# A change to a kernel

A Trainium2 kernel in raw Bass. Each change is traced through the code before it is run; then its result is given, and at the end why.

## The inputs

From the reference program:

~~~python
kernel_name = 'mk_adaln_d1_jaxref_r4_b06c38'
~~~

The reference program's inputs, by name, type and shape:

~~~text
L0_attn_x: float32 [1, 2048, 512]
L0_attn_w_qkv: float32 [512, 1536]
L0_attn_b_qkv: float32 [1536]
L0_attn_w_out: float32 [512, 512]
L0_attn_b_out: float32 [512]
L0_ffn_gate_up_packed: int32 [2816, 64]
L0_ffn_gate_up_scales: float16 [4, 2816]
L0_ffn_down_packed: int32 [512, 176]
L0_ffn_down_scales: float16 [11, 512]
L0_c: float32 [1, 512]
L0_wmod: float32 [512, 3072]
~~~

## The kernel

This version passes the check below. Parts that the changes do not touch are left out, as marked.

~~~python
from contextlib import ExitStack
import concourse.bass as bass
from concourse import mybir
P = 128
S, D, H = 2048, 512, 16
HD = D // H
KT = D // P
C = 512
TC = C // P
NC = S // C
ST = S // P
HG = P // HD
NG = H // HG
NI = 1408
IT = NI // P
GU = 2 * NI
WG = 16
NIB = 8
DN = IT * D // NG
# ... lines 20 to 24 left out
DOWN_SCALE = 2.0 ** 14
SA, CA, GA, SB, CB, GB = range(6)
F32, F32R = mybir.dt.float32, mybir.dt.float32r
F16, BF16, I32 = mybir.dt.float16, mybir.dt.bfloat16, mybir.dt.int32
# ... lines 29 to 31 left out
def attention_and_feed_forward(nc, io, keep):
# ... lines 33 to 36 left out
    PW = PC // PIECES
# ... lines 38 to 41 left out
    START = {(g, c): ROUND.index((g, c, 0)) for g in range(NG) for c in range(NC)}
# ... lines 43 to 51 left out
        first, end = (0, START[0, 3] - 3) if g == 0 else (START[g - 1, 3] - 2, START[g, 3] - 2)
# ... lines 53 to 84 left out
    def bank_width(c, t, b):
        return (t + 1) * P if b == c else C
# ... lines 87 to 101 stand in the diff
    QS = 4
    with ExitStack() as ctx:
        def sb(name, offset, shape, dt=F32):
            return nc.alloc_sbuf_tensor_at(name, shape, dt, offset=HOME + offset)
        def sem(name):
            return ctx.enter_context(nc.semaphore(name))
        q_st = [sb("q_st0", 0, [P, HG, S], F16), sb("q_st1", 69632, [P, HG, S], F16)]
        k_st = [sb("k_st0", 187008, [P, HG, S], F16), sb("k_st1", 86016, [P, HG, S], F16)]
        v_g = [sb("v_g0", 16384, [P, ST, P]), sb("v_g1", 102400, [P, ST, P])]
        w_gu_all = sb("w_gu", 24576, [P, KT * GU], F16)
        w_dn_all = sb("w_dn", 47104, [P, IT * D], F32R)
# ... lines 113 to 121 left out
        gate_rows = sb("gate_rows", 203392, [P, 2, D])
# ... lines 123 to 134 left out
        rstd = sb("rstd_c", 210784, [P, 2, TC])
        sq = sb("sq", 210816, [P, TC])
        rms = sb("rms", 210848, [P, 2, TC])
        folded = sb("folded", -64, [P, C // HD])
        wo_hi = sb("wo_hi", 0, [P, KT, D], F32R)
# ... lines 140 to 150 stand in the diff
        h1 = sb("h1", 108544, [P, 2, C])
        h1_hi = sb("h1_hi", 112640, [P, HB, C], F32R)
        h1_lo = sb("h1_lo", 118784, [P, HB, C], F32R)
        squares = sb("squares", 124928, [P, D])
# ... lines 155 to 176 left out
        w_gu = w_gu_all[:, :].rearrange("p (k n) -> p k n", k=KT)
        w_dn = w_dn_all[:, :].rearrange("p (t o) -> p t o", t=IT)
        sc_gu = sc[:, :].rearrange("p (o k) -> p o k", k=KT)
# ... lines 180 to 189 left out
        acc_ps = [acc0, acc1, acc2, acc3]
# ... lines 191 to 196 left out
        qkv_silu_done = sem("silu_done")
# ... lines 198 to 276 left out
        lo_loaded = [sem(f"lo_loaded{n}") for n in range(len(LO_PARTS))]
        consts_c = sem("consts_c")
        scaled = sem("scaled")
# ... lines 280 to 287 stand in the diff
        bias_added = sem("bias_added")
# ... lines 289 to 292 left out
        sd_done = sem("sd_done_c")
        rstd_done = sem("rstd_done_c")
        xn_done = sem("xn_done_c")
        tp_done = sem("tp_done_c")
        ht_done = sem("ht_done_c")
        h_hi_done = sem("h_hi_done_c")
        h_lo_done = sem("h_lo_done_c")
        a_ready = sem("a_ready")
        a_read = sem("a_read")
        d_ready = sem("d_ready")
        d_read = sem("d_read")
        silu_done = sem("silu_done_c")
        h1_done = sem("h1_done")
# ... lines 306 to 313 stand in the diff
        normed = sem("normed")
        out_ready = sem("out_ready")
        last_row_out = sem("last_row_out")
        last_h1_done = sem("last_h1_done")
        last_h1_lo_done = sem("last_h1_lo_done")
# ... lines 319 to 334 stand in the diff
            sp.dma_start(shift[:, :], io["shifts"]).then_inc(shift_loaded, 16)
            def projections():
                for started in (*qk_out, *v_out):
                    sp.sem_inc(started, 1)
                def load_first(i):
                    cols = slice(i * C, (i + 1) * C)
# ... lines 341 to 354 left out
                def load_x(i):
                    sp.dma_start(qkv_xs[:, :, :], io["x"][bass.ds(i * C, C), :]
                                 .rearrange("(t p) d -> p t d", p=P)).then_inc(qkv_x_loaded, 16)
# ... lines 358 to 396 left out
            def spread(n):
# ... lines 398 to 401 left out
                sp.dma_start(recip[:, :],
# ... lines 403 to 432 stand in the diff
                    sp.dma_start(wo_stage[:, :, :], io["w_out"].rearrange("k p d -> p k d")).then_inc(wo_loaded, 16)
                    load_x(0)
                if at == Y0_AT:
                    sp.wait_ge(wo_split, 3 * KT)
                    sp.wait_ge(y_out[0], 8 * LAST * NC + 16)
                    load_y(0)
                for (g, c), start in START.items():
                    if at == start + STEPS[c] + FOLD:
                        fold(g * NC + c)
# ... lines 442 to 455 stand in the diff
            for started in (h1_done, h1_lo_done):
                pool.sem_inc(started, 1)
            pool.sem_inc(down_lo_done, 1)
# ... lines 459 to 462 left out
            def values(n):
                return code[:, n % 2, :].bitcast(F16).rearrange("p (w h) -> p w h", h=2)[:, :, 1]
            def down_count(n):
                return n // (2 * PIECES) * (2 * DOWN_PIECES) + n % (2 * PIECES)
            def unpack(n):
                g, p = PIECE_ORDER[n]
                pool.wait_ge(masked, n + 1)
                nc.gpsimd.tensor_tensor(w_gu_all[:, g * GU + p * PW:g * GU + (p + 1) * PW], values(n),
                                        full_scale[:, :].to_broadcast([P, PW]), ALU.mult).then_inc(decoded, 1)
            def unpack_down(n):
# ... lines 473 to 481 left out
                high = w_dn_all[:, at:at + PW]
# ... lines 483 to 499 left out
            def send(n):
                pool.wait_ge(y_done, n + 2)
                g, c = divmod(n, NC)
                pool.dma_start(io["y_cols"][g * P:(g + 1) * P, c * C:(c + 1) * C], y[:, c % 2, :])\
                    .then_inc(y_out[n % 2], 16)
            def gate_out_weights(k):
# ... lines 506 to 508 left out
                nc.gpsimd.tensor_tensor(wo_stage[:, k, :], wo_stage[:, k, :], gate_rows[:, 0, :], ALU.mult)\
                  .then_inc(wo_split, 1)
                pool.wait_ge(wo_split, 3 * k + 1)
                nc.gpsimd.tensor_copy(wo_hi[:, k, :], wo_stage[:, k, :]).then_inc(wo_split, 1)
# ... lines 513 to 550 stand in the diff
                nc.gpsimd.memset(qkv_eps[:, :], EPS).then_inc(const_done, 1)
# ... lines 552 to 573 left out
            for at in range(len(ROUND)):
                for (g, c), start in START.items():
                    if at == start + STEPS[c] + SEND:
                        send(g * NC + c)
# ... lines 578 to 583 left out
                        unpack(n)
# ... lines 585 to 601 stand in the diff
            act.sem_inc(y_copied, 1)
            act.sem_inc(sums_copied, 1)
            act.sem_inc(a_read, 1)
            entry = [0]
            def rows(g, c):
                act.wait_ge(sc_ready, entry[0] + 1)
                for j in range(HG):
                    nc.scalar.copy(q_st[g % 2][ROWM:ROWM + 1, j, c * C:(c + 1) * C],
# ... lines 610 to 619 left out
            def copy_out(g, c):
# ... lines 621 to 624 left out
                nc.scalar.copy(y[:, c % 2, :], y_ps[:, :]).then_inc(y_copied, 1)
                if n:
                    act.wait_ge(sums_out, 16 * n)
                nc.scalar.copy(sums_sb[:, :], sum_ps[:, :]).then_inc(sums_copied, 1)
            def deviation(i):
                act.wait_ge(mv_done, i * TC + TC)
                nc.scalar.activation(rstd[:, 0, :], mv[:, :, 1], ACT.Sqrt, bias=eps[:, 0:1]).then_inc(sd_done, 1)
            def modulate(i, f):
                act.wait_ge(tp_done, i * KT + f + 1)
# ... lines 634 to 702 stand in the diff
                if n == 6:
# ... lines 704 to 711 left out
            def projections():
                act.sem_inc(qk_evac, 2)
                act.sem_inc(qkv_ht_done, 1)
# ... lines 715 to 723 left out
                nc.scalar.activation(c_row[:, :], c_row[:, :], ACT.Silu).then_inc(qkv_silu_done, 1)
                nc.scalar.preload_act_table(ACT.Sqrt)
                def deviation(i):
                    act.wait_ge(qkv_mv_done, i * TC + TC)
                    nc.scalar.activation(qkv_rstd[:, 0, :], qkv_mv[:, :, 1], ACT.Sqrt, bias=qkv_eps[:, :]).then_inc(qkv_sd_done, 1)
                def modulate(i, tiles=range(KT)):
                    for f in tiles:
                        act.wait_ge(qkv_tp_done, i * KT + f + 2)
                        act.wait_ge(qkv_h_lo_done, i * KT + 1)
                        nc.scalar.activation(qkv_ht[:, f, :], tp[f][:, :], ACT.Identity, bias=mods[:, SA, f:f + 1],
                                             scale=mods[:, CA, f:f + 1]).then_inc(qkv_ht_done, 1)
# ... lines 735 to 747 left out
                def chunk(i, more):
                    for n in range(QK):
# ... lines 750 to 756 left out
                        nc.scalar.activation(qf[:, n % 2, :], qk_ps[n % 2][:, :], ACT.Identity,
                                             bias=bias_qk[:, n:n + 1],
                                             scale=HD ** -0.5 if n < KT else 1.0).then_inc(qk_evac, 1)
# ... lines 760 to 782 left out
            deviation(0)
            copy_out(LAST, NC - 1)
# ... lines 785 to 794 stand in the diff
                nc.scalar.activation(squares[:, :], acc_ps[t][:, :], ACT.Square,
                                     accum_out=sq[:, t:t + 1]).then_inc(rows_squared, 1)
                act.wait_ge(rows_squared, (NC - 1) * TC + t + 1)
                nc.scalar.activation(rms[:, 0, t:t + 1], sq[:, t:t + 1], ACT.Sqrt, bias=eps[:, 1:2],
                                     scale=DOWN_SCALE ** 2 / D).then_inc(rms_done, 1)
        @block.vector
        def _(dve):
            nc.vector.memset(ones[:, :], 1.0).then_inc(consts, 1)
            dve.sem_inc(mx_free, MX0 + XR)
            for started in (y_done, x1_done):
                dve.sem_inc(started, 1)
            dve.sem_inc(decoded, 2)
            dve.sem_inc(d_read, DB)
# ... lines 808 to 832 left out
            def invert_sums(n):
                dve.wait_ge(folded_loaded, 16 * (n + 1))
                nc.vector.reciprocal(folded[:, :], folded[:, :]).then_inc(recip_done, 1)
            def scale_heads(n):
                dve.wait_ge(recip_loaded, 16 * (n + 1))
                dve.wait_ge(y_copied, n + 2)
                nc.vector.tensor_tensor(y[:, n % NC % 2, :], y[:, n % NC % 2, :], recip[:, :], ALU.mult).then_inc(y_done, 1)
# ... lines 840 to 847 left out
            def split_y(i, t):
                if t == 0:
                    dve.wait_ge(y_loaded, i * 16 + 16)
                dve.wait_ge(prod_ready, i * TC + max(0, t - 1) + 1)
                cols = slice(t * P, (t + 1) * P)
                nc.vector.tensor_copy(y_hi[:, t % 2, :, :], xy[:, :, cols]).then_inc(y_hi_done, 1)
                dve.wait_ge(y_hi_done, i * TC + t + 1)
                nc.vector.tensor_tensor(y_lo[:, t % 2, :, :], xy[:, :, cols], y_hi[:, t % 2, :, :].bitcast(F32),
                                        ALU.subtract).then_inc(y_lo_done, 1)
            def residual(i, t):
                dve.wait_ge(prod_ready, i * TC + t + 2)
                dve.wait_ge(bias_added, i * TC + t + 1)
                nc.vector.tensor_tensor(row_tile(i, t), row_tile(i, t), front_bank(i, t)[:, :], ALU.add)\
                  .then_inc(x1_done, 1)
            def statistics(i, t):
                dve.wait_ge(x1_done, i * TC + t + 2)
                dve.sem_inc(rows_seen, 1)
                nc.vector.bn_stats(stats[:, t, :], row_tile(i, t)).then_inc(stats_done, 1)
# ... lines 866 to 916 stand in the diff
                for t in range(TC):
# ... lines 918 to 960 stand in the diff
                dve.sem_inc(qk_lo_done, 1)
                def statistics(i, t):
                    if i == 0:
                        dve.wait_ge(x0_loaded[t], 16)
                    elif t == 0:
                        dve.wait_ge(qkv_x_loaded, i * 16)
                    nc.vector.bn_stats(qkv_stats[:, t, :], qkv_xs[:, t, :]).then_inc(qkv_stats_done, 1)
                    dve.wait_ge(qkv_stats_done, i * TC + t + 1)
                    dve.sem_inc(stats_seen, 1)
                    nc.vector.bn_aggr(qkv_mv[:, t, :], qkv_stats[:, t, :]).then_inc(qkv_mv_done, 1)
                def normalize(i):
                    dve.wait_ge(qkv_sd_done, i + 1)
                    nc.vector.reciprocal(qkv_rstd[:, 1, :], qkv_rstd[:, 0, :]).then_inc(qkv_rstd_done, 1)
                    dve.wait_ge(qkv_rstd_done, i + 1)
                    dve.wait_ge(qkv_tp_done, i * KT + 1)
                    for t in range(TC):
                        nc.vector.tensor_scalar(qkv_xn[:, t, :], qkv_xs[:, t, :], qkv_mv[:, t, 0:1], qkv_rstd[:, 1, t:t + 1],
                                                ALU.subtract, ALU.mult).then_inc(qkv_xn_done, 1)
                def split_h(i, tiles=range(KT)):
                    if i > 1:
                        dve.wait_ge(qk_ready, (i - 1) * QK + 1)
                        dve.wait_ge(v_ready, (i - 1) * TC + 1)
                    for f in tiles:
                        dve.wait_ge(qkv_ht_done, i * KT + f + 2)
                        nc.vector.tensor_copy(qkv_h_hi[:, i % 2, f, :], qkv_ht[:, f, :]).then_inc(qkv_h_hi_done, 1)
                        dve.wait_ge(qkv_h_hi_done, i * KT + f + 1)
                        nc.vector.tensor_tensor(qkv_h_lo[:, i % 2, f, :], qkv_ht[:, f, :], qkv_h_hi[:, i % 2, f, :].bitcast(F32),
                                                ALU.subtract).then_inc(qkv_h_lo_done, 1)
# ... lines 989 to 1068 left out
            for at in range(len(ROUND)):
# ... lines 1070 to 1074 left out
                for part in range(KT):
                    a, b = len(todo) * part // KT, len(todo) * (part + 1) // KT
                    maxima(todo[a:b])
                    for (g, c), start in START.items():
                        if at == start + STEPS[c] + TURN and part == 0:
                            invert_sums(g * NC + c)
                        if at == start + STEPS[c] + SCALE and part == 0:
                            scale_heads(g * NC + c)
                    for n in PIECES_AT[at] if part % 2 == 0 else []:
                        decode(n, part // 2)
                if at in FRONT_AT:
                    t = FRONT_AT[at]
                    if t + 2 < TC:
# ... lines 1088 to 1100 stand in the diff
        def _(pe):
            pe.sem_inc(step_done, NSTEP + PR)
            pe.sem_inc(prod_ready, 1)
# ... lines 1104 to 1184 left out
            def sums(at):
# ... lines 1186 to 1189 left out
                for j in range(HG):
                    last = nc.tensor.matmul(sum_ps[j * HD:(j + 1) * HD, a:C], ones[:, :],
                                            prob[:, at % PR, j, a:C], start=(k == 0), stop=(k == STEPS[c] - 1),
# ... lines 1193 to 1199 stand in the diff
                    elif t == TC - 1:
                        pe.wait_ge(x1_done, 2)
                elif t:
                    pe.wait_ge(x1_done, i * TC + t + 1)
                pe.wait_ge(y_lo_done, i * TC + t + 1)
# ... lines 1205 to 1209 left out
            def transposes(i, f):
# ... lines 1211 to 1213 left out
                elif turn_bank(i, f) is f_ps:
                    pe.wait_ge(ht_done, i * KT + f)
# ... lines 1216 to 1272 stand in the diff
                pe.sem_inc(qk_ready, 1)
                pe.sem_inc(v_ready, 1)
# ... lines 1275 to 1282 left out
                def project(i, kind, n):
                    if i == 0:
                        pe.wait_ge(w_lo_done, slices_needed(kind, n))
# ... lines 1286 to 1289 left out
                    for f in range(KT):
                        if (kind, n) == UNITS[0]:
                            pe.wait_ge(qkv_h_lo_done, i * KT + f + 2)
                        if kind == "qk":
                            cols = slice(n * P, (n + 1) * P)
# ... lines 1295 to 1349 left out
            for f in range(KT):
# ... lines 1351 to 1360 stand in the diff
            return ctx.enter_context(nc.sbuf_tensor(name, shape, dt))
        keep = {
            "ident": sb("ident", [P, P]), "ident16": sb("ident16", [P, P], F16), "identb": sb("identb", [P, P], BF16),
# ... lines 1364 to 1366 left out
        io["w_dn_lo"] = nc.dram_tensor("w_dn_lo", [P, IT * D], F32R, kind="Internal").ap()
        for name, shape, dt in (("qk_parts", [2 * KT, 2, P, S], F16), ("v_rows", [S, D], F32), ("y_cols", [D, S], F32),
                                ("gate_row", [2, D], F32),
                                ("sums_row", [HG, C], F32), ("recip_row", [HG, C], F32)):
            io[name] = nc.dram_tensor(name, shape, dt, kind="Internal").ap()
        attention_and_feed_forward(nc, io, keep)
def kernel(L0_attn_x, L0_attn_w_qkv, L0_attn_b_qkv, L0_attn_w_out, L0_attn_b_out, L0_ffn_gate_up_packed,
# ... lines 1374 to 1382 left out
    gu = a["L0_ffn_gate_up_packed"][gu_order].T.reshape(KT, WG, GU)
    dn = a["L0_ffn_down_packed"][fo].T.reshape(IT, WG, D).transpose(1, 0, 2).reshape(WG, NG, DN).transpose(1, 0, 2)
# ... lines 1385 to 1402 left out
    io = {k: nc.dram_tensor(f"in_{k}", v.shape, mybir.dt.from_np(v.dtype), kind="ExternalInput").ap()
          for k, v in arrays.items()}
    io["out"] = nc.dram_tensor("out_0", (S, D), F32, kind="ExternalOutput").ap()
# ... lines 1406 to 1410 left out
~~~

## The check

Each version is built for the chip and then run in the instruction-level simulator with its race detector on. The run must end, and the outputs must be finite and agree with the reference within bounds. A version can fail by a data race, a semaphore race, a deadlock, NaN or inf, wrong values, a read of memory that it has not written, or a refusal by the build. The simulator fills memory that was never written with NaN and refuses most reads of bytes that still belong to an earlier tile.

## Change 1, to the kernel above

~~~diff
--- before.py
+++ after.py
@@ -87,15 +87,22 @@
     LAG = 2
     HB = LAG + 1
     DB = 2
-    NA, ND = IT * 2, IT * 2 * (KT - 1)
     TILE = [("gu", 0, 1), ("dn", 0), ("gu", 1, 1), ("slot", 0), ("gu", 0, 2), ("gu", 0, 0), ("dn", 1), ("gu", 1, 2),
             ("slot", 1), ("gu", 0, 3), ("gu", 1, 0), ("dn", 2), ("gu", 1, 3), ("dn", 3)]
-    TAIL_AT = {(1, 0): 0, (1, 1): 1, (2, 0): 2, (2, 1): 3}
-    PROD_AT = {(5, 0): 0, (5, 1): 1, (6, 0): 2, (6, 1): 3}
-    NORM_AT = 7
-    TP_AT = {(8, 1): 0, (9, 0): 1, (9, 1): 2, (10, 0): 3}
-    def d_place(o, s, k):
-        return (o * (KT - 1) + k - 1) * 2 + s
+    ACC_AT = {(1, 1): 0, (1, 2): 1, (2, 0): 2}
+    TAIL_AT = {(2, 1): 0, (2, 2): 1, (3, 1): 2, (3, 2): 3}
+    SPLIT_Y_AT = {(2, 1): 0, (2, 2): 1}
+    PROD_AT = {(3, 0): 0, (3, 1): 1, (4, 0): 2, (4, 1): 3}
+    ROOTS_AT = (5, 1)
+    NORM_AT = {(6, 1): (0, 1), (6, 2): (2, 3)}
+    TAIL_NORM_AT = {(6, 3): 0, (7, 1): 1, (7, 2): 2, (7, 3): 3}
+    TP_AT = {(7, 0): 0, (7, 1): 1, (8, 0): 2, (8, 1): 3}
+    SPLIT_H_AT = {(8, 1): 0, (8, 2): 1, (9, 1): 2, (9, 2): 3}
+    BIAS_ROWS_AT = {1: (0, 1), 2: (2, 3)}
+    FINISH_AT = {8: (0, 1), 9: (2, 3)}
+    NT = NC * IT
+    def d_place(n, s, k):
+        return n * (KT - 1) * 2 + (k - 1) * 2 + s
     LO_PARTS = ((0, 2), (2, 5), (5, IT))
     HOME = 18432
     QK = 2 * KT
@@ -140,11 +147,12 @@
         wo_lo = sb("wo_lo", 8192, [P, KT, D], F32R)
         wo_stage = sb("wo_stage", 16384, [P, KT, D])
         xy = sb("xy", 16384, [P, KT, C])
-        x1 = sb("x1", 187008, [P, 2 * TC, D])
+        x1 = [sb("x1_0", 187008, [P, TC, D]), sb("x1_1", 195200, [P, TC, D]), sb("x1_2", 135168, [P, TC, D])]
         y_hi = sb("y_hi", 165888, [P, 2, KT, P], F32R)
         y_lo = sb("y_lo", 169984, [P, 2, KT, P], F32R)
-        h_hi = sb("h_hi_c", 174080, [P, KT, C], F16)
-        h_lo = sb("h_lo_c", 178176, [P, KT, C], F16)
+        h_hi = [sb("h_hi_c0", 174080, [P, KT, C], F16), sb("h_hi_c1", 126976, [P, KT, C], F16)]
+        h_lo = [sb("h_lo_c0", 178176, [P, KT, C], F16), sb("h_lo_c1", 131072, [P, KT, C], F16)]
+        rows_out = sb("rows_out", 143360, [P, TC, D])
         w_dn_lo = sb("w_dn_lo_sb", 69632, [P, IT, D], F32R)
         ht = sb("ht_c", 92160, [P, KT, C])
         gu = sb("gu", 100352, [P, 2, 2, C])
@@ -280,8 +288,6 @@
         gab_done = sem("gab_done")
         y_loaded = sem("y_loaded")
         x_loaded = sem("x_loaded_c")
-        xy_free = sem("xy_free")
-        x_free = sem("x_free")
         y_hi_done = sem("y_hi_done")
         y_lo_done = sem("y_lo_done")
         prod_ready = sem("prod_ready")
@@ -306,8 +312,7 @@
         h1_hi_done = sem("h1_hi_done")
         h1_lo_done = sem("h1_lo_done")
         acc_ready = sem("acc_ready")
-        acc_by_act = sem("acc_by_act")
-        acc_by_dve = sem("acc_by_dve")
+        acc_copied = sem("acc_copied")
         rows_squared = sem("rows_squared")
         rms_done = sem("rms_done")
         rms_inv = sem("rms_inv")
@@ -319,16 +324,14 @@
         out_sent = sem("out_sent")
         block = ctx.enter_context(nc.Block())
         FIRST_BANKS = (f_ps, acc_ps[2], acc_ps[3], acc_ps[1])
-        def is_last_tile(i, o):
-            return isinstance(i, int) and (i, o) == (NC - 1, IT - 1)
+        def is_last_tile(n):
+            return n == NT - 1
         def front_bank(i, t):
-            return FIRST_BANKS[t % (TC - 1)] if isinstance(i, int) and i == 0 else f_ps
+            return FIRST_BANKS[t % (TC - 1)] if i == 0 else f_ps
         def turn_bank(i, f):
-            return FIRST_BANKS[f] if isinstance(i, int) and i == 0 else f_ps
-        def x1_rows(i, t, n=1):
-            return x1[:, bass.ds((i & 1) * TC + t, n), :]
+            return FIRST_BANKS[f] if i == 0 else f_ps
         def row_tile(i, t):
-            return x1_rows(i, t).rearrange("p a d -> p (a d)")
+            return x1[i % 3][:, t, :]
         @block.sync
         def _(sp):
             sp.dma_start(k_st[0][ROWM:ROWM + 1, :, :], io["minus_unit"]).then_inc(units_loaded[0], 16)
@@ -403,30 +406,19 @@
                              io["recip_row"].rearrange("j (a e) -> j a e", a=1).to_broadcast([HG, HD, C]))\
                   .then_inc(recip_loaded, 16)
             def load_y(i):
-                sp.dma_start(xy[:, :, :], io["y_cols"][:, bass.ds(i * C, C)]
+                sp.wait_ge(tp_done, i * KT)
+                sp.dma_start(xy[:, :, :], io["y_cols"][:, i * C:(i + 1) * C]
                              .rearrange("(f p) s -> p f s", p=P)).then_inc(y_loaded, 16)
             def load_x(i):
-                sp.dma_start(x1_rows(i, 0, TC), io["x"][bass.ds(i * C, C), :]
+                sp.dma_start(x1[i % 3][:, :, :], io["x"][i * C:(i + 1) * C, :]
                              .rearrange("(t p) d -> p t d", p=P)).then_inc(x_loaded, 16)
-            def tail(i, last=False):
+            def tail(i):
                 for t in range(TC):
-                    if last and t == TC - 1:
+                    if (i, t) == (NC - 1, TC - 1):
                         sp.wait_ge(last_row_out, 1)
                     else:
                         sp.wait_ge(out_ready, i * TC + t + 1)
-                    sp.dma_start(io["out"][bass.ds(i * C + t * P, P), :], ht[:, t, :]).then_inc(out_sent, 16)
-            def chunk(i, first, last):
-                if not last:
-                    sp.wait_ge(tp_done, i * KT + KT)
-                    sp.wait_ge(y_loaded, i * 16 + 16)
-                    sp.sem_inc(xy_free, 1)
-                    load_y(i + 1)
-                if not first:
-                    tail(i - 1)
-                if not last:
-                    sp.wait_ge(x_loaded, i * 16 + 16)
-                    sp.sem_inc(x_free, 1)
-                    load_x(i + 1)
+                    sp.dma_start(io["out"][i * C + t * P:i * C + (t + 1) * P, :], rows_out[:, t, :]).then_inc(out_sent, 16)
             for at in range(len(ROUND) + FOLD + 1):
                 if at == START[LAST, 0]:
                     sp.wait_ge(step_done, LAST * NSTEP + NSTEP + PR)
@@ -442,14 +434,20 @@
                     if at == start + STEPS[c] + SPREAD:
                         spread(g * NC + c)
             sp.wait_ge(y_out[1], 8 * LAST * NC + 16)
-            chunk(0, True, False)
+            load_y(1)
+            for i in range(1, 3):
+                load_x(i)
             spread(NG * NC - 1)
             for n in range(2):
                 sp.wait_ge(y_out[n], 8 * NG * NC)
-            with sp.Fori(1, NC - 1) as i:
-                chunk(i, False, False)
-            chunk(NC - 1, False, True)
-            tail(NC - 1, True)
+            for i in range(NC):
+                if i + 2 < NC:
+                    load_y(i + 2)
+                if i:
+                    tail(i - 1)
+                if i == 1:
+                    load_x(i + 2)
+            tail(NC - 1)
             sp.wait_ge(out_sent, 16 * NC * TC)
         @block.gpsimd
         def _(pool):
@@ -513,38 +511,42 @@
                 pool.wait_ge(wo_split, 3 * k + 2)
                 nc.gpsimd.tensor_tensor(wo_lo[:, k, :], wo_stage[:, k, :], wo_hi[:, k, :].bitcast(F32),
                                         ALU.subtract).then_inc(wo_split, 1)
-            def add_bias(i):
-                pool.wait_ge(gab_done, 1)
-                pool.wait_ge(x_loaded, i * 16 + 16)
-                for t in range(TC):
+            def add_bias(i, tiles):
+                if 0 in tiles:
+                    pool.wait_ge(gab_done, 1)
+                    pool.wait_ge(x_loaded, i * 16 + 16)
+                for t in tiles:
                     nc.gpsimd.tensor_tensor(row_tile(i, t), row_tile(i, t), gab[:, :], ALU.add)\
                       .then_inc(bias_added, 1)
-            def hidden(i, o):
-                pool.wait_ge(silu_done, i * IT + o + 1)
-                pool.wait_ge(d_read, i * ND + DB + d_place(o, 1, KT - 1) + 1)
-                nc.gpsimd.tensor_tensor(h1[:, o % 2, :], h1[:, o % 2, :], gu[:, o % 2, 1, :], ALU.mult)\
+            def hidden(n):
+                pool.wait_ge(silu_done, n + 1)
+                pool.wait_ge(d_read, DB + d_place(n, 1, KT - 1) + 1)
+                nc.gpsimd.tensor_tensor(h1[:, n % 2, :], h1[:, n % 2, :], gu[:, n % 2, 1, :], ALU.mult)\
                   .then_inc(h1_done, 1)
-            def low(i, o):
-                pool.wait_ge(h1_hi_done, i * IT + o + 1)
-                nc.gpsimd.tensor_tensor(h1_lo[:, o % HB, :], h1[:, o % 2, :], h1_hi[:, o % HB, :].bitcast(F32),
+            def low(n):
+                pool.wait_ge(h1_hi_done, n + 1)
+                nc.gpsimd.tensor_tensor(h1_lo[:, n % HB, :], h1[:, n % 2, :], h1_hi[:, n % HB, :].bitcast(F32),
                                         ALU.subtract).then_inc(h1_lo_done, 1)
-            def finish(i, tiles=range(TC)):
+            def finish(i, tiles):
                 for t in tiles:
                     pool.wait_ge(normed, i * TC + t + 1)
-                    nc.gpsimd.tensor_tensor(ht[:, t, :], ht[:, t, :], row_tile(i, t), ALU.add).then_inc(out_ready, 1)
+                    nc.gpsimd.tensor_tensor(rows_out[:, t, :], rows_out[:, t, :], row_tile(i, t), ALU.add)\
+                      .then_inc(out_ready, 1)
             OVER = [n for n in range(NG * NC - NC, NG * NC) if START[LAST, n % NC] + STEPS[n % NC] + SEND >= len(ROUND)]
-            def chunk(i, first, last):
-                for o in range(IT + 1):
-                    if o >= 1 and not (last and o == IT):
-                        hidden(i, o - 1)
-                        low(i, o - 1)
-                    if not first and o == 3:
-                        finish(i - 1)
-                    if not last and o == 4:
-                        add_bias(i + 1)
-                    if first and o == 9:
-                        for n in OVER:
-                            send(n)
+            def feed_forward():
+                for n in range(NT):
+                    i, o = divmod(n, IT)
+                    if n:
+                        hidden(n - 1)
+                        low(n - 1)
+                    if i < NC - 1:
+                        add_bias(i + 1, BIAS_ROWS_AT.get(o, ()))
+                    if i:
+                        finish(i - 1, FINISH_AT.get(o, ()))
+                    elif o == 7:
+                        for y_n in OVER:
+                            send(y_n)
+                finish(NC - 1, range(TC - 1))
             def masks():
                 ident, ident16, identb = keep["ident"], keep["ident16"], keep["identb"]
                 mask_qk, mask_kq = keep["mask_qk"], keep["mask_kq"]
@@ -585,17 +587,13 @@
                 if at in WO_AT:
                     gate_out_weights(WO_AT[at])
                 if at == BIAS_AT:
-                    add_bias(0)
+                    add_bias(0, range(TC))
             pool.wait_ge(step_done, NG * NSTEP + NSTEP + PR)
             pool.wait_ge(down_out, 16 * NG * DOWN_PIECES)
             for (a, b), loaded in zip(LO_PARTS, lo_loaded):
                 pool.dma_start(w_dn_lo[:, a:b, :], io["w_dn_lo"].rearrange("p (t o) -> p t o", t=IT)[:, a:b, :])\
                   .then_inc(loaded, 16)
-            chunk(0, True, False)
-            with pool.Fori(1, NC - 1) as i:
-                chunk(i, False, False)
-            chunk(NC - 1, False, True)
-            finish(NC - 1, range(TC - 1))
+            feed_forward()
         @block.scalar
         def _(act):
             act.sem_inc(prob_ready, 1)
@@ -634,69 +632,69 @@
                 nc.scalar.activation(ht[:, f, :], turn_bank(i, f)[:, :], ACT.Identity,
                                      bias=keep["ffn_mod"][:, 0, f:f + 1],
                                      scale=keep["ffn_mod"][:, 1, f:f + 1]).then_inc(ht_done, 1)
-            def first_sum(i, o, s):
-                act.wait_ge(h1_done, i * IT + max(0, o - 1) + 1)
-                act.wait_ge(a_ready, i * NA + 2 * o + s + 1)
-                nc.scalar.activation(gu[:, o % 2, s, :], a_ps[:, :], ACT.Copy,
-                                     scale=sc_gu[:, s * IT + o, 0:1]).then_inc(a_read, 1)
-            def silu(i, o):
-                act.wait_ge(d_read, i * ND + DB + d_place(o, 0, KT - 1) + 1)
-                act.wait_ge(h1_lo_done, i * IT + max(0, o - 1) + 1)
-                nc.scalar.activation(h1[:, o % 2, :], gu[:, o % 2, 0, :], ACT.Silu).then_inc(silu_done, 1)
-            def high(i, o):
-                if is_last_tile(i, o):
+            def first_sum(n, s):
+                act.wait_ge(h1_done, max(n, 1))
+                act.wait_ge(a_ready, 2 * n + s + 1)
+                nc.scalar.activation(gu[:, n % 2, s, :], a_ps[:, :], ACT.Copy,
+                                     scale=sc_gu[:, s * IT + n % IT, 0:1]).then_inc(a_read, 1)
+            def silu(n):
+                act.wait_ge(d_read, DB + d_place(n, 0, KT - 1) + 1)
+                act.wait_ge(h1_lo_done, max(n, 1))
+                nc.scalar.activation(h1[:, n % 2, :], gu[:, n % 2, 0, :], ACT.Silu).then_inc(silu_done, 1)
+            def high(n):
+                if is_last_tile(n):
                     act.wait_ge(last_h1_done, 1)
                 else:
-                    act.wait_ge(h1_done, i * IT + o + 2)
-                nc.scalar.activation(h1_hi[:, o % HB, :], h1[:, o % 2, :], ACT.Copy).then_inc(h1_hi_done, 1)
-            def acc_out(i):
-                act.wait_ge(h_lo_done, i * KT + 2 * KT)
-                for t in (1, 3):
-                    act.wait_ge(acc_ready, i * TC + t + 1)
-                    nc.scalar.copy(ht[:, t, :], acc_ps[t][:, :]).then_inc(acc_by_act, 1)
+                    act.wait_ge(h1_done, n + 2)
+                nc.scalar.activation(h1_hi[:, n % HB, :], h1[:, n % 2, :], ACT.Copy).then_inc(h1_hi_done, 1)
+            def acc_out(i, t):
+                if i and t == 0:
+                    act.wait_ge(out_sent, i * (16 * TC))
+                act.wait_ge(acc_ready, i * TC + t + 1)
+                nc.scalar.copy(rows_out[:, t, :], acc_ps[t][:, :]).then_inc(acc_copied, 1)
             def square_rows(i, t):
-                if t % 2:
-                    act.wait_ge(acc_by_act, i * 2 + t // 2 + 1)
-                else:
-                    act.wait_ge(acc_by_dve, i * 2 + t // 2 + 1)
+                act.wait_ge(acc_copied, i * TC + t + 1)
                 if t:
                     act.wait_ge(rows_squared, i * TC + t)
-                nc.scalar.activation(squares[:, :], ht[:, t, :], ACT.Square,
+                nc.scalar.activation(squares[:, :], rows_out[:, t, :], ACT.Square,
                                      accum_out=sq[:, t:t + 1]).then_inc(rows_squared, 1)
             def root(i):
                 act.wait_ge(rows_squared, i * TC + TC)
                 nc.scalar.activation(rms[:, 0, :], sq[:, :], ACT.Sqrt, bias=eps[:, 1:2], scale=DOWN_SCALE ** 2 / D)\
                   .then_inc(rms_done, 1)
-            def chunk(i, first, last):
-                if not first:
-                    acc_out(i - 1)
+            def feed_forward():
+                def between(i, o, place):
+                    if i and i <= NC - 1:
+                        if (o, place) in ACC_AT:
+                            acc_out(i - 1, ACC_AT[o, place])
+                            if ACC_AT[o, place] == 2:
+                                acc_out(i - 1, 3)
+                        if (o, place) in TAIL_AT:
+                            square_rows(i - 1, TAIL_AT[o, place])
+                        if (o, place) == ROOTS_AT:
+                            root(i - 1)
+                    if i < NC - 1:
+                        if (o, place) == ROOTS_AT:
+                            deviation(i + 1)
+                        if (o, place) in TP_AT:
+                            modulate(i + 1, TP_AT[o, place])
                 for s in range(2):
-                    first_sum(i, 0, s)
-                for o in range(IT + 1):
-                    if o >= 1:
-                        silu(i, o - 1)
-                    if (o, 0) in TAIL_AT and not first:
-                        square_rows(i - 1, TAIL_AT[o, 0])
-                    if (o, 0) in TP_AT and not last:
-                        modulate(i + 1, TP_AT[o, 0])
-                    if o + 1 < IT:
-                        first_sum(i, o + 1, 0)
-                    if o >= 1:
-                        high(i, o - 1)
-                    if last and o == IT:
+                    first_sum(0, s)
+                for n in range(NT + 1):
+                    i, o = divmod(n, IT)
+                    if n:
+                        silu(n - 1)
+                    between(i, o, 0)
+                    if n + 1 < NT:
+                        first_sum(n + 1, 0)
+                    if n:
+                        high(n - 1)
+                    if n == NT:
                         nc.scalar.preload_act_table(ACT.Sqrt)
-                    if (o, 1) in TAIL_AT and not first:
-                        square_rows(i - 1, TAIL_AT[o, 1])
-                        if TAIL_AT[o, 1] == TC - 1:
-                            root(i - 1)
-                    if (o, 1) in TP_AT and not last:
-                        if TP_AT[o, 1] == 0 and not first:
-                            act.wait_ge(out_sent, i * (16 * TC))
-                        modulate(i + 1, TP_AT[o, 1])
-                    if o + 1 < IT:
-                        first_sum(i, o + 1, 1)
-                    if o == NORM_AT and not last:
-                        deviation(i + 1)
+                    between(i, o, 1)
+                    if n + 1 < NT:
+                        first_sum(n + 1, 1)
+                    between(i, o, 2)
             def load(g, n):
                 s = g % 2
                 act.wait_ge(step_done, (g - 1) * NSTEP + NSTEP + PR)
@@ -785,10 +783,7 @@
             act.wait_ge(scaled, 1)
             for f in range(KT):
                 modulate(0, f)
-            chunk(0, True, False)
-            with act.Fori(1, NC - 1) as i:
-                chunk(i, False, False)
-            chunk(NC - 1, False, True)
+            feed_forward()
             for t in range(TC):
                 act.wait_ge(acc_ready, (NC - 1) * TC + t + 1)
                 act.wait_ge(rows_squared, (NC - 1) * TC + t)
@@ -866,51 +861,45 @@
                 dve.wait_ge(stats_done, i * TC + t + 1)
                 dve.sem_inc(rows_seen, 1)
                 nc.vector.bn_aggr(mv[:, t, :], stats[:, t, :]).then_inc(mv_done, 1)
-            def normalize(i):
-                dve.wait_ge(sd_done, i + 1)
-                nc.vector.reciprocal(rstd[:, 1, :], rstd[:, 0, :]).then_inc(rstd_done, 1)
-                dve.wait_ge(rstd_done, i + 1)
-                dve.wait_ge(y_lo_done, i * TC + TC)
-                for t in range(TC):
+            def normalize(i, tiles):
+                if 0 in tiles:
+                    dve.wait_ge(sd_done, i + 1)
+                    nc.vector.reciprocal(rstd[:, 1, :], rstd[:, 0, :]).then_inc(rstd_done, 1)
+                    dve.wait_ge(rstd_done, i + 1)
+                    dve.wait_ge(y_lo_done, i * TC + TC)
+                for t in tiles:
                     nc.vector.tensor_scalar(xy[:, t, :], row_tile(i, t), mv[:, t, 0:1], rstd[:, 1, t:t + 1],
                                             ALU.subtract, ALU.mult).then_inc(xn_done, 1)
-            def split_h(i):
-                for f in range(KT):
-                    dve.wait_ge(ht_done, i * KT + f + 1)
-                    nc.vector.tensor_copy(h_hi[:, f, :], ht[:, f, :]).then_inc(h_hi_done, 1)
-                    dve.wait_ge(h_hi_done, i * KT + f + 1)
-                    nc.vector.tensor_tensor(h_lo[:, f, :], ht[:, f, :], h_hi[:, f, :],
-                                            ALU.subtract).then_inc(h_lo_done, 1)
-            def add_group(i, o, s, k):
-                n = d_place(o, s, k)
-                dve.wait_ge(d_ready, i * ND + n + 1)
+            def split_h(i, f):
+                dve.wait_ge(ht_done, i * KT + f + 1)
+                nc.vector.tensor_copy(h_hi[i % 2][:, f, :], ht[:, f, :]).then_inc(h_hi_done, 1)
+                dve.wait_ge(h_hi_done, i * KT + f + 1)
+                nc.vector.tensor_tensor(h_lo[i % 2][:, f, :], ht[:, f, :], h_hi[i % 2][:, f, :],
+                                        ALU.subtract).then_inc(h_lo_done, 1)
+            def add_group(n, s, k):
+                m = d_place(n, s, k)
+                dve.wait_ge(d_ready, m + 1)
                 if k == 1:
-                    dve.wait_ge(a_read, i * NA + 2 * o + s + 2)
+                    dve.wait_ge(a_read, 2 * n + s + 2)
                 else:
-                    dve.wait_ge(d_read, i * ND + DB + d_place(o, s, k - 1) + 1)
-                nc.vector.scalar_tensor_tensor(out=gu[:, o % 2, s, :], in0=d_ps[n % DB][:, :],
-                                               scalar=sc_gu[:, s * IT + o, k:k + 1], in1=gu[:, o % 2, s, :],
+                    dve.wait_ge(d_read, DB + d_place(n, s, k - 1) + 1)
+                nc.vector.scalar_tensor_tensor(out=gu[:, n % 2, s, :], in0=d_ps[m % DB][:, :],
+                                               scalar=sc_gu[:, s * IT + n % IT, k:k + 1], in1=gu[:, n % 2, s, :],
                                                op0=ALU.mult, op1=ALU.add).then_inc(d_read, 1)
-            def acc_out(i):
-                for t in (0, 2):
-                    dve.wait_ge(acc_ready, i * TC + t + 1)
-                    nc.vector.tensor_copy(ht[:, t, :], acc_ps[t][:, :]).then_inc(acc_by_dve, 1)
-            def tail_norm(i, tiles):
-                if 0 in tiles:
+            def tail_norm(i, t):
+                if t == 0:
                     dve.wait_ge(rms_done, i + 1)
                     nc.vector.reciprocal(rms[:, 1, :], rms[:, 0, :]).then_inc(rms_inv, 1)
                     dve.wait_ge(rms_inv, i + 1)
-                for t in tiles:
-                    nc.vector.scalar_tensor_tensor(out=ht[:, t, :], in0=ht[:, t, :], scalar=rms[:, 1, t:t + 1],
-                                                   in1=gate_rows[:, 1, :], op0=ALU.mult, op1=ALU.mult)\
-                      .then_inc(normed, 1)
-            def hidden_last(i, o):
-                dve.wait_ge(silu_done, i * IT + o + 1)
-                dve.wait_ge(d_read, i * ND + DB + d_place(o, 1, KT - 1) + 1)
-                nc.vector.tensor_tensor(h1[:, o % 2, :], h1[:, o % 2, :], gu[:, o % 2, 1, :], ALU.mult)\
+                nc.vector.scalar_tensor_tensor(out=rows_out[:, t, :], in0=rows_out[:, t, :], scalar=rms[:, 1, t:t + 1],
+                                               in1=gate_rows[:, 1, :], op0=ALU.mult, op1=ALU.mult).then_inc(normed, 1)
+            def hidden_last(n):
+                dve.wait_ge(silu_done, n + 1)
+                dve.wait_ge(d_read, DB + d_place(n, 1, KT - 1) + 1)
+                nc.vector.tensor_tensor(h1[:, n % 2, :], h1[:, n % 2, :], gu[:, n % 2, 1, :], ALU.mult)\
                   .then_inc(last_h1_done, 1)
-                dve.wait_ge(h1_hi_done, i * IT + o + 1)
-                nc.vector.tensor_tensor(h1_lo[:, o % HB, :], h1[:, o % 2, :], h1_hi[:, o % HB, :].bitcast(F32),
+                dve.wait_ge(h1_hi_done, n + 1)
+                nc.vector.tensor_tensor(h1_lo[:, n % HB, :], h1[:, n % 2, :], h1_hi[:, n % HB, :].bitcast(F32),
                                         ALU.subtract).then_inc(last_h1_lo_done, 1)
             def rows_last(i):
                 dve.wait_ge(out_sent, i * (16 * TC))
@@ -918,43 +907,41 @@
                     dve.wait_ge(rms_done, i + t + 1)
                     nc.vector.reciprocal(rms[:, 1, t:t + 1], rms[:, 0, t:t + 1]).then_inc(rms_inv, 1)
                     dve.wait_ge(rms_inv, i + t + 1)
-                    nc.vector.scalar_tensor_tensor(out=ht[:, t, :], in0=acc_ps[t][:, :], scalar=rms[:, 1, t:t + 1],
+                    nc.vector.scalar_tensor_tensor(out=rows_out[:, t, :], in0=acc_ps[t][:, :], scalar=rms[:, 1, t:t + 1],
                                                    in1=gate_rows[:, 1, :], op0=ALU.mult, op1=ALU.mult)\
                       .then_inc(normed, 1)
                 dve.wait_ge(normed, i * TC + TC)
-                nc.vector.tensor_tensor(ht[:, TC - 1, :], ht[:, TC - 1, :], row_tile(i, TC - 1), ALU.add)\
+                nc.vector.tensor_tensor(rows_out[:, TC - 1, :], rows_out[:, TC - 1, :], row_tile(i, TC - 1), ALU.add)\
                   .then_inc(last_row_out, 1)
-            def chunk(i, first, last):
-                if not first:
-                    acc_out(i - 1)
-                for o in range(IT):
+            def prepare(i, o, k):
+                place = o * (KT - 1) + k - 1
+                for (tile, slot), t in PROD_AT.items():
+                    after = place - (tile * (KT - 1) + slot)
+                    if after == 0:
+                        residual(i, t)
+                    if after == 1:
+                        statistics(i, t)
+                    if after == 2 and t + 2 < TC:
+                        split_y(i, t + 2)
+                if (o, k) in SPLIT_Y_AT:
+                    split_y(i, SPLIT_Y_AT[o, k])
+                normalize(i, NORM_AT.get((o, k), ()))
+                if (o, k) in SPLIT_H_AT:
+                    split_h(i, SPLIT_H_AT[o, k])
+            def feed_forward():
+                for n in range(NT):
+                    i, o = divmod(n, IT)
                     for k in range(1, KT):
                         for s in range(2):
-                            add_group(i, o, s, k)
-                        if not first and (o, k) == (3, 1):
-                            tail_norm(i - 1, (2, 3))
-                        if not last:
-                            place = o * (KT - 1) + k - 1
-                            for (tile, slot), t in PROD_AT.items():
-                                after = place - (tile * (KT - 1) + slot)
-                                if after == 0:
-                                    residual(i + 1, t)
-                                if after == 1:
-                                    statistics(i + 1, t)
-                                if after == 2 and t + 2 < TC:
-                                    split_y(i + 1, t + 2)
-                            if o == 3 and k < KT - 1:
-                                split_y(i + 1, k - 1)
-                    if not first and o == 2:
-                        tail_norm(i - 1, (0, 1))
-                    if first and o == 4:
-                        invert_sums(NG * NC - 1)
-                    if first and o == 7:
-                        scale_heads(NG * NC - 1)
-                    if not last and o == NORM_AT:
-                        normalize(i + 1)
-                if not last:
-                    split_h(i + 1)
+                            add_group(n, s, k)
+                        if i < NC - 1:
+                            prepare(i + 1, o, k)
+                        if i and (o, k) in TAIL_NORM_AT:
+                            tail_norm(i - 1, TAIL_NORM_AT[o, k])
+                        if (n, k) == (1, 1):
+                            invert_sums(NG * NC - 1)
+                        if (n, k) == (5, 1):
+                            scale_heads(NG * NC - 1)
             def projections():
                 dve.sem_inc(v_evac, 2)
                 dve.sem_inc(qkv_h_lo_done, 1)
@@ -1088,13 +1075,11 @@
                         split_y(0, t + 2)
                     residual(0, t)
                     statistics(0, t)
-            normalize(0)
-            split_h(0)
-            chunk(0, True, False)
-            with dve.Fori(1, NC - 1) as i:
-                chunk(i, False, False)
-            chunk(NC - 1, False, True)
-            hidden_last(NC - 1, IT - 1)
+            normalize(0, range(TC))
+            for f in range(KT):
+                split_h(0, f)
+            feed_forward()
+            hidden_last(NT - 1)
             dve.wait_ge(gate_scaled, 1)
             rows_last(NC - 1)
         @block.tensor
@@ -1193,7 +1178,7 @@
                                             tile_position=(0, j * HD))
                 last.then_inc(step_done, 1)
             def out_product(i, t):
-                if isinstance(i, int) and i == 0:
+                if i == 0:
                     if t == 0:
                         pe.wait_ge(wo_split, 3 * KT)
                         pe.wait_ge(mx_free, MX0 + XR + len(UNIT))
@@ -1216,57 +1201,60 @@
                 for t in range(TC):
                     last = nc.tensor.transpose(turn_bank(i, f)[:, t * P:(t + 1) * P], xy[:, t, f * P:(f + 1) * P], ident[:, :])
                 last.then_inc(tp_done, 1)
-            def group_sum(i, o, s, k):
+            def group_sum(n, s, k):
+                i, o = divmod(n, IT)
                 cols = slice((s * IT + o) * P, (s * IT + o + 1) * P)
                 if o == s == 0:
                     pe.wait_ge(h_lo_done, i * KT + k + 1)
                 if k:
-                    n = d_place(o, s, k)
-                    if isinstance(i, int) and i == 0 and n == 0:
+                    m = d_place(n, s, k)
+                    if m == 0:
                         pe.wait_ge(y_copied, NG * NC + 1)
                         pe.wait_ge(sums_copied, NG * NC + 1)
-                    pe.wait_ge(d_read, i * ND + n + 1)
-                    out, ready = d_ps[n % DB], d_ready
+                    pe.wait_ge(d_read, m + 1)
+                    out, ready = d_ps[m % DB], d_ready
                 else:
-                    pe.wait_ge(a_read, i * NA + 2 * o + s + 1)
+                    pe.wait_ge(a_read, 2 * n + s + 1)
                     out, ready = a_ps, a_ready
-                nc.tensor.matmul(out[:, :], w_gu[:, k, cols], h_hi[:, k, :], start=True, stop=False)
-                nc.tensor.matmul(out[:, :], w_gu[:, k, cols], h_lo[:, k, :], start=False, stop=True)\
+                nc.tensor.matmul(out[:, :], w_gu[:, k, cols], h_hi[i % 2][:, k, :], start=True, stop=False)
+                nc.tensor.matmul(out[:, :], w_gu[:, k, cols], h_lo[i % 2][:, k, :], start=False, stop=True)\
                   .then_inc(ready, 1)
-            def down(i, t, r, first):
+            def down(n, r):
+                i, t = divmod(n, IT)
                 if r == 0:
-                    if is_last_tile(i, t):
+                    if is_last_tile(n):
                         pe.wait_ge(last_h1_lo_done, 1)
                     else:
-                        pe.wait_ge(h1_lo_done, i * IT + t + 2)
-                if t == 0 and not first:
-                    pe.wait_ge(acc_by_act if r % 2 else acc_by_dve, (i - 1) * 2 + r // 2 + 1)
+                        pe.wait_ge(h1_lo_done, n + 2)
+                if t == 0 and i:
+                    pe.wait_ge(acc_copied, (i - 1) * TC + r + 1)
                 for (a, _), loaded in zip(LO_PARTS, lo_loaded):
-                    if (t, r) == (a, 0) and first:
+                    if (n, r) == (a, 0):
                         pe.wait_ge(loaded, 16)
                 toks = slice(r * P, (r + 1) * P)
-                nc.tensor.matmul(acc_ps[r][:, :], h1_hi[:, t % HB, toks], w_dn[:, t, :], start=(t == 0), stop=False)
-                nc.tensor.matmul(acc_ps[r][:, :], h1_hi[:, t % HB, toks], w_dn_lo[:, t, :], start=False, stop=False)
-                last = nc.tensor.matmul(acc_ps[r][:, :], h1_lo[:, t % HB, toks], w_dn[:, t, :], start=False,
+                nc.tensor.matmul(acc_ps[r][:, :], h1_hi[:, n % HB, toks], w_dn[:, t, :], start=(t == 0), stop=False)
+                nc.tensor.matmul(acc_ps[r][:, :], h1_hi[:, n % HB, toks], w_dn_lo[:, t, :], start=False, stop=False)
+                last = nc.tensor.matmul(acc_ps[r][:, :], h1_lo[:, n % HB, toks], w_dn[:, t, :], start=False,
                                         stop=(t == IT - 1))
                 if t == IT - 1:
                     last.then_inc(acc_ready, 1)
-            def chunk(i, first, last):
+            def feed_forward():
                 for s in range(2):
-                    group_sum(i, 0, s, 0)
-                for o in range(IT + LAG):
+                    group_sum(0, s, 0)
+                for n in range(NT + LAG):
+                    i, o = divmod(n, IT)
                     for kind, *which in TILE:
-                        if kind == "gu" and o + (which[1] == 0) < IT:
-                            group_sum(i, o + (which[1] == 0), *which)
-                        if kind == "dn" and o >= LAG:
-                            down(i, o - LAG, which[0], first)
-                        if kind == "slot":
+                        if kind == "gu" and n + (which[1] == 0) < NT:
+                            group_sum(n + (which[1] == 0), *which)
+                        if kind == "dn" and n >= LAG:
+                            down(n - LAG, which[0])
+                        if kind == "slot" and i < NC - 1:
                             at = (o, which[0])
-                            if at in PROD_AT and not last:
+                            if at in PROD_AT:
                                 if PROD_AT[at] == 0:
                                     pe.wait_ge(ht_done, i * KT + KT)
                                 out_product(i + 1, PROD_AT[at])
-                            if at in TP_AT and not last:
+                            if at in TP_AT:
                                 transposes(i + 1, TP_AT[at])
             def projections():
                 pe.sem_inc(qkv_tp_done, 1)
@@ -1351,10 +1339,7 @@
                 transposes(0, f)
             pe.wait_ge(decoded, NPIECE + 2)
             pe.wait_ge(down_hi_done, NG * DOWN_PIECES)
-            chunk(0, True, False)
-            with pe.Fori(1, NC - 1) as i:
-                chunk(i, False, False)
-            chunk(NC - 1, False, True)
+            feed_forward()
 def adaln_layer(nc, io):
     with ExitStack() as ctx:
         def sb(name, shape, dt=F32):
~~~

### Trace

1. The diff in order.
 - Schedules: the single `TAIL_AT`/`PROD_AT`/`TP_AT` tables become finer ones. `d_place` now takes a flat tile n, with NT = 4*11 = 44.
 - Buffers: `x1` becomes three buffers (187008, 195200, 135168). `h_hi`/`h_lo` get second copies (126976, 131072). `rows_out` is new at 143360.
 - Semaphores: `xy_free`, `x_free`, `acc_by_act` and `acc_by_dve` go; `acc_copied` comes.
 - SP: `load_y` gains a `tp_done` wait, `load_x(1)` and `load_x(2)` are issued together, and the chunk loop is unrolled.
 - Pool: `hidden` and `low` use flat indices.
 - ACT: all four accumulator copies move here, into `rows_out`; `between` places the rest.
 - DVE: `normalize`, `split_h` and `tail_norm` are spread by slot; `prepare` is new.
 - PE: flat n, and `h_hi[i % 2]`.

2. Do the new buffers overlap each other?
 - `squares` is 124928 to 126976 and `h_hi_c1` is 126976 to 131072 (4*512*2 = 4096 bytes).
 - `h_lo_c1` ends at 135168, `x1_2` (4*512*4 = 8192) ends at 143360, and `rows_out` ends at 151552, below `y_hi` at 165888.
 - `x1_0` and `x1_1` fill 187008 to 203392, where `gate_rows` starts.
 - The printed ranges are disjoint. Other attention buffers in this region are on left-out lines.

3. Can SP write `x1_2` while attention still uses those bytes?
 - `load_y(1)` executes `sp.wait_ge(tp_done, i * KT)`, which is 4, before `load_x(1)` and `load_x(2)` on the same queue.
 - `tp_done` reaches 4 only after `transposes(0, 3)`, which PE runs after all its attention matmuls. PE matmuls complete in program order.
 - That orders PE's attention reads before the loads. The addresses of other buffers in those bytes lie on left-out lines.

4. Is `xy` safe?
 - `load_y(2)` waits for `tp_done` 8 and `load_y(3)` for 12, so the transposes of chunks 1 and 2 have read `xy` first.
 - Those transposes need `normalize`, which needs `y_lo_done`, which needs `y_loaded` of that chunk. Hence load i has fully landed before load i+1 is issued, and `y_loaded` never has two DMAs in flight.

5. Is `x_loaded` protected the same way?
 - The removed block read `sp.wait_ge(x_loaded, i * 16 + 16)`, `sp.sem_inc(x_free, 1)`, `load_x(i + 1)`. Each x load was issued only after the previous one had its full 16.
 - The new block is `for i in range(1, 3): load_x(i)`. The body of `load_x` is one `dma_start` with `.then_inc(x_loaded, 16)` and no wait.
 - `load_x(0)` takes the count to 16. Loads 1 and 2 are then both in flight, and the count heads for 48.
 - The consumer is `pool.wait_ge(x_loaded, i * 16 + 16)` in `add_bias(1, (0, 1))`, which is 32, at o = 1 of chunk 0.

6. Can that 32 be met by the wrong increments?
 - The Trainium skill's DMA page says a transfer's 16 come from engines that finish independently, and that completion is not FIFO per issuing engine. It states that with two DMAs in flight on one semaphore, a wait for the first's total can pass on the second's early completions.
 - Each x load covers 128 partitions, so k = 16 engines. If load 1 has 15 increments and load 2 has 1, the count is 32 while 8 partitions of `x1_1` have not landed.
 - Pool would then read and write `row_tile(1, 0)` before the data arrives.
 - Could something between the loads and Pool's wait close it? `gab_done` and the `hidden(0)` waits concern other engines' work, and none of them observes load 1. `add_bias(2)` waits for 48, the full total, but it comes later. SP itself never waits on `x_loaded` in the new code. The suspicion stands.

7. Does load 3 add to it? `load_x(3)` follows `tail(0)`, which waits for `out_ready` 4, produced by `finish(0, (2, 3))` at o = 9 of chunk 1. `add_bias(2, ...)` ran on Pool at o = 1 and 2 of that chunk, after its wait for 48. So load 3 is ordered behind that wait, and `x1_0` has been read by then. Only the pair 1 and 2 is exposed.

8. Is there a cycle round the accumulators?
 - PE at n = 13 runs `down(11, 0)` and waits for `acc_copied` 1. ACT issues `acc_out(0, 0)` at (1, 1), n = 12, after `first_sum(13, 0)` and `high(11)`.
 - `acc_ready` 1 comes from `down(10, 0)` at PE n = 12, and group sum (13, 0, 0) is issued in that same tile. `high(11)` needs `hidden(11)`, whose sums were issued earlier.
 - `acc_out(0, 1)` to `acc_out(0, 3)` need the `dn` 1 to 3 entries of PE n = 12, which precede the blocked entry. This chain advances.

9. Does `rows_out` get overwritten early? Before chunk i's copy, `acc_out(i, 0)` waits for `out_sent` at 64*i. Later tails cannot be issued until that copy leads to `out_ready`, so the total is exact: 64 for i = 1, 128 for i = 2. For the last chunk `rows_last` waits for 192 itself.

10. Are the doubled `h_hi`/`h_lo` safe? `split_h(2, ...)` writes slot 0 in chunk 1 at (8, 1). DVE has by then waited on `d_ready` for chunk 1 sums, which PE completes after its chunk 0 reads of slot 0. `group_sum` at tile 11 waits for `h_lo_done` 5 with k = 0, matching `split_h(1, 0)`.

11. Are SP's late waits on `y_out` cyclic? `spread(15)` needs `invert_sums` at (1, 1), `scale_heads` at (5, 1) needs the spread, and the leftover sends run at Pool o = 7. None of these needs `load_y(2)`, so SP proceeds.

12. Weighing: the schedules, slots and accumulator hand-offs close on printed lines. The one open place is `x_loaded`, where two unordered DMAs feed the same count and Pool's wait for 32 can be satisfied by a mixture of them. The ambiguity is in the ordering itself, whatever the timing, and a detector of semaphore races should report it when load 2 is issued or at Pool's wait. Stale data in `x1_1` would be its consequence. The forecast is a semaphore race on `x_loaded`.

Verdict before the run: it fails with a semaphore race (chance of passing: 20 in 100).

### Result

The version failed with a semaphore race.

~~~text
SemaphoreRace: Pool (I-763) waits for semaphore $203 x_loaded_c >= 32, which can be met by SP (I-443) (incremented it to 32) and also by SP (I-444) (incremented it to 48): on hardware the wait may pass after either.
~~~

## Trying a fix

Step 5 found it and step 6 explained it: I-443 is `load_x(1)`, counting to 32, and I-444 is `load_x(2)`, counting to 48, against Pool's wait for 32. SP must again wait for `i * 16` before load i. Inside `load_x`, that also covers load 3.

~~~diff
--- before.py
+++ after.py
@@ -411,4 +411,5 @@
                              .rearrange("(f p) s -> p f s", p=P)).then_inc(y_loaded, 16)
             def load_x(i):
+                sp.wait_ge(x_loaded, i * 16)
                 sp.dma_start(x1[i % 3][:, :, :], io["x"][i * C:(i + 1) * C, :]
                              .rearrange("(t p) d -> p t d", p=P)).then_inc(x_loaded, 16)
~~~

Load 2 is now issued only after the full 32, so its increments follow those that Pool's wait counted. Load 1 depends on nothing behind it on SP, so no cycle forms; load 0 waits for 0, as `load_y(0)` already does on `tp_done`. The three buffers and the early prefetch stay. The remaining risk is a second fault hidden behind the first, likely a reuse of attention bytes on left-out lines; the other printed counts close. Chance of passing: 85 in 100.

The patched version passed the check.

The run confirms that one `sp.wait_ge(x_loaded, i * 16)` removes the report and closes no cycle; the patched version was not run on a chip. It cures the fault but gives up the overlap of loads 1 and 2, and holds SP's later work, `spread(NG * NC - 1)` first, behind load 1. For load 3 it is spare order, by step 7. The forecast's attention bytes were a guess at left-out lines; no report came.

## Why change 1 failed

The deciding rule is that an increment which a wait did not count, and which could stand in for one that it counted, is safe only if it is ordered after that wait or after the increments it counted. The Trainium skill's DMA page supplies the reason: a transfer's 16 increments come from engines that finish independently. Before the change, SP's own wait on `x_loaded` before each next load gave that order.

On a chip. A chip could be harmed: by the page's rule Pool could add the bias to rows of `x1_1` not yet landed. The stale data itself was not run.

The trace in hindsight. Steps 5 and 6 decided it.

Step 10 is inexact in one place: it puts `split_h(2, ...)` "in chunk 1 at (8, 1)", which holds only for f = 0; f = 1 to 3 come at (8, 2), (9, 1) and (9, 2). Its sentence that DVE has by then waited on `d_ready` for chunk 1 sums is true for all four. The closure is unaffected.

Step 2 passed over one printed attention buffer: `k_st0` spans 187008 to 203392, the bytes of `x1_0` and `x1_1`, which the old `x1` covered too. Steps 2 and 3 left other attention buffers in the reused bytes to left-out lines; the patched version keeps those addresses and ran clean, which settles them for the simulator only. The doubts over `xy`, `rows_out` and the accumulator cycle likewise gave no report there. No second fault was named.

To carry over. When a change unrolls or prefetches DMA loads, list each wait removed from the issuing queue and check that no two loads now in flight increment one semaphore on which a consumer waits for the earlier load's total.
